# A change to a kernel

A Trainium2 kernel in Tile for eight cores. Each change is traced through the code before it is run; then its result is given, and at the end why.

## The inputs

From the reference program:

~~~python
kernel_name = 'mk_macaron_d1_jaxref_r8_adf06d'
~~~

The reference program's inputs, by name, type and shape, before any split over the cores:

~~~text
L0_attn_x: bfloat16 [4, 512, 256]
L0_attn_wq: bfloat16 [2048, 256]
L0_attn_wk: bfloat16 [512, 256]
L0_attn_wv: bfloat16 [512, 256]
L0_attn_wo: bfloat16 [256, 2048]
L0_attn_key_weights: bfloat16 [16]
L0_ffn_router_w: bfloat16 [256, 8]
L0_ffn_router_b: bfloat16 [8]
L0_ffn_expert_w: bfloat16 [8, 256, 256]
L0_ffn_expert_b: bfloat16 [8, 256]
L0_ffn_proj_w: bfloat16 [256, 256]
L0_ffn_proj_b: bfloat16 [256]
L0_ffn_norm_w: bfloat16 [256]
~~~

## The kernel

This version passes the check below.

~~~python
import numpy as np
import ml_dtypes
from concourse import mybir, bass
from concourse.libnrt import PhysicalAddress, get_dma_mask_from_physical, logical_to_physical_core_id
from concourse.kernels.custom_comms.operand import DstId, remote_transfer
ALL = ("core_a", "core_b", "hbm")
BF = mybir.dt.bfloat16
F32 = mybir.dt.float32
U32 = mybir.dt.uint32
ACT = mybir.ActivationFunctionType
ALU = mybir.AluOpType
PE, POOL, SP = mybir.EngineType.PE, mybir.EngineType.Pool, mybir.EngineType.SP
S, D, E, HD, NH = 512, 256, 8, 128, 16
SCALE = HD ** -0.5
def input_shard_spec():
    return {
        "L0_attn_x": (("core_a", "core_b"), None, None),
        "L0_attn_wq": (ALL, None),
        "L0_attn_wk": (("core_a", "core_b"), "hbm"),
        "L0_attn_wv": (("core_a", "core_b"), "hbm"),
        "L0_attn_wo": (None, ALL),
        "L0_attn_key_weights": (ALL,),
    }
def _tables():
    half = HD // 2
    inv = 1.0 / 10000.0 ** (np.arange(half, dtype=np.float32) / half)
    t = np.zeros((2, 128, 640), np.float32)
    for p in range(2):
        tok = np.concatenate([128 * j + 64 * p + np.arange(64) for j in range(4)]).astype(np.float32)
        ang = inv[:, None] * tok[None, :]
        c, s = np.cos(ang), np.sin(ang)
        t[p, :64, 0:256] = c
        t[p, 64:, 0:256] = c
        t[p, :64, 256:512] = s
        t[p, 64:, 256:512] = -s
        tri = (np.arange(64)[:, None] <= np.arange(64)[None, :]).astype(np.float32)
        oth = np.full((64, 64), float(p), np.float32)
        t[p, :64, 512:576], t[p, 64:, 512:576] = tri, oth
        t[p, :64, 576:640], t[p, 64:, 576:640] = oth, tri
    return t.astype(ml_dtypes.bfloat16)
def _consts():
    c = np.zeros((128, 136), np.float32)
    c[:, :128] = np.eye(128)
    c[:, 128:] = np.arange(8)[None, :]
    return c.astype(ml_dtypes.bfloat16)
def _phys(lg, node):
    return logical_to_physical_core_id(lg, node, trn_type="TRN2")
NARMS = 128 if [_phys(i, 0) for i in range(128)] == [_phys(i, 1) for i in range(128)] else 512
def kernel(tc, ins, outs):
    nc = tc.nc
    x, out = ins["L0_attn_x"], outs[0]
    V, A, G, T, SY = nc.vector, nc.scalar, nc.gpsimd, nc.tensor, nc.sync
    tabs = nc.inline_tensor(_tables(), name="ropemask")
    cons = nc.inline_tensor(_consts(), name="consts")
    import contextlib
    with contextlib.ExitStack() as st:
        cp = st.enter_context(tc.sbuf_pool(name="const", bufs=1))
        wp = st.enter_context(tc.sbuf_pool(name="work", bufs=2))
        pp = st.enter_context(tc.psum_pool(name="ps", bufs=1))
        def sb(shape, dt, name):
            return cp.tile(shape, dt, name=name)
        def ps(tag, bufs, dt=F32, n=512):
            return pp.tile([128, n], dt, name=tag, tag=tag, bufs=bufs)
        pid = SY.partition_id()
        par = SY.snap(pid & 1)
        wqn = sb([128, 2, 256], BF, "wqn")
        wkvn = sb([128, 256], BF, "wkvn")
        won = sb([128, 2, 256], BF, "won")
        kwb = sb([128, 2], BF, "kwb")
        con = sb([128, 136], BF, "con")
        xin = sb([128, 2, 256], BF, "xin")
        ew = sb([128, 2, 8, 256], BF, "ew")
        pw = sb([128, 2, 256], BF, "pw")
        rw = sb([128, 2, 8], BF, "rw")
        nw = sb([128, 256], BF, "nw")
        tab = sb([128, 640], BF, "tab")
        ident = con[:, 0:128]
        iota = con[:, 128:136]
        warm = sb([128, 512], BF, "warm")
        V.memset(warm[:], 0.0)
        brow = sb([128, 2312], BF, "brow")
        V.memset(brow[:, 0:2048], 0.0)
        V.memset(brow[:, 2048:2312], 0.0)
        ones = sb([128, 128], BF, "ones")
        V.memset(ones[:], 1.0)
        eb, pb, rb = brow[:, 0:2048], brow[:, 2048:2304], brow[:, 2304:2312]
        mhalf = sb([128, 1], F32, "mhalf")
        V.memset(mhalf[:], -0.5)
        xv = x[0].rearrange("(q j s i) d -> s q j i d", q=2, j=2, s=2)
        ewv = ins["L0_ffn_expert_w"].rearrange("e (h k) f -> k h e f", k=128)
        for q in range(2):
            SY.dma_start(out=xin[:, q, :], in_=xv[bass.ds(par, 1), q].rearrange("o j i d -> (o j) i d"))
        A.dma_start(out=con[:], in_=cons[:, :])
        for ih in range(2):
            G.dma_start(out=ew[:, ih, 0:4, :], in_=ewv[:, ih, 0:4, :])
            SY.dma_start(out=ew[:, ih, 4:8, :], in_=ewv[:, ih, 4:8, :])
        A.dma_start(out=rw[:], in_=ins["L0_ffn_router_w"].rearrange("(h k) e -> k h e", k=128))
        A.dma_start(out=eb[0:1, :], in_=ins["L0_ffn_expert_b"][:, :].rearrange("e f -> (e f)").unsqueeze(0))
        A.dma_start(out=rb[0:1, :], in_=ins["L0_ffn_router_b"][:].unsqueeze(0))
        A.dma_start(out=pb[0:1, :], in_=ins["L0_ffn_proj_b"][:].unsqueeze(0))
        A.dma_start(out=wqn[:], in_=ins["L0_attn_wq"].rearrange("(h p) i -> p h i", p=128))
        A.dma_start(out=kwb[:], in_=ins["L0_attn_key_weights"][:].partition_broadcast(128))
        SY.dma_start(out=pw[:], in_=ins["L0_ffn_proj_w"].rearrange("(h k) f -> k h f", k=128))
        A.dma_start(out=wkvn[:, 0:128], in_=ins["L0_attn_wk"][:, :])
        SY.dma_start(out=wkvn[:, 128:256], in_=ins["L0_attn_wv"][:, :])
        A.dma_start(out=won[:], in_=ins["L0_attn_wo"].rearrange("(h p) i -> p h i", p=128))
        SY.dma_start(out=nw[:], in_=ins["L0_ffn_norm_w"][:].partition_broadcast(128))
        SY.dma_start(out=tab[:], in_=tabs[bass.ds(par, 1), :, :].rearrange("o p f -> (o p) f"))
        nwh = sb([128, 256], BF, "nwh")
        epsc = sb([128, 2], F32, "epsc")
        V.memset(epsc[:, 0:1], 1e-5)
        V.memset(epsc[:, 1:2], 1e-6)
        pmh = sb([128, 2], F32, "pmh")
        V.memset(pmh[:, 0:1], 0.5)
        V.memset(pmh[:, 1:2], -0.5)
        prime = sb([128, 1], F32, "prime")
        A.activation(out=prime[:], in_=mhalf[:], func=ACT.Silu)
        idrep = sb([128, 128, 8], BF, "idrep")
        V.tensor_copy(idrep[:], ident.unsqueeze(2).to_broadcast([128, 128, 8]))
        wmine = sb([128, 1280], BF, "wmine")
        wall = sb([128, 8, 1280], BF, "wall")
        KK = sb([128, 2, 2, 2, 64, 4], BF, "KK")
        VV = sb([128, 2, 2, 4, 129], BF, "VV")
        fin = sb([128, 2, 2, 4, 256], BF, "fin")
        fs = sb([128, 2, 256], BF, "fs")
        V.memset(VV[:, :, :, :, 128:129], 1.0)
        class LN:
            def __init__(self, xa, dst, tag):
                self.xa, self.dst, self.tag = xa, dst, tag
            def stats(self):
                tag = self.tag
                stt = wp.tile([128, 6], F32, name="st" + tag, tag="st")
                V.bn_stats(stt[:], self.xa)
                self.mv = wp.tile([128, 2], F32, name="mv" + tag, tag="mv")
                V.bn_aggr(self.mv[:], stt[:])
                self.rs = wp.tile([128, 1], F32, name="rs" + tag, tag="rs")
                ve = wp.tile([128, 1], F32, name="ve" + tag, tag="ve")
                G.tensor_tensor(out=ve[:], in0=self.mv[:, 1:2], in1=epsc[:, 0:1], op=ALU.add)
                G.tensor_tensor(out=self.rs[:], in0=ve[:], in1=mhalf[:], op=ALU.pow)
            def norm(self):
                self.xn = wp.tile([128, 256], BF, name="xn" + self.tag, tag="xn")
                V.tensor_scalar(out=self.xn[:], in0=self.xa, scalar1=self.mv[:, 0:1], scalar2=self.rs[:],
                                op0=ALU.subtract, op1=ALU.mult)
            def tr(self):
                pt = ps("t", 1, BF, 1024)
                for ih in range(2):
                    T.transpose(pt[:, ih * 128:ih * 128 + 128], self.xn[:, ih * 128:ih * 128 + 128], ident)
                V.tensor_copy(self.dst, pt[:, 0:256].rearrange("p (h t) -> p h t", h=2))
        class FFN:
            def __init__(self, xa, xo, tag, bank):
                self.xa, self.xo, self.tag, self.bank = xa, xo, tag, bank
                self.xnT = self.t("xT", [2, 128], BF)
                self.ln = LN(xa, self.xnT[:], tag)
                self.ph = {}
            def t(self, n, shape, dt=F32):
                return wp.tile([128] + shape, dt, name=n + self.tag, tag=n)
            def rt(self):
                t = self.t
                self.py = ps(self.bank, 1)
                pl = self.py[:, 256:264]
                for ih in range(2):
                    T.matmul(pl, lhsT=self.xnT[:, ih, :], rhs=rw[:, ih, :], start=ih == 0, stop=False)
                T.matmul(pl, lhsT=ones[:], rhs=rb[:], start=False, stop=True)
                mx, mi, df, th, lg = t("mx", [8]), t("mi", [8], U32), t("df", [1]), t("th", [1]), t("lg", [8])
                V.tensor_copy(lg[:], pl)
                V.max(out=mx[:], in_=lg[:])
                V.tensor_tensor(out=df[:], in0=mx[:, 0:1], in1=mx[:, 1:2], op=ALU.subtract)
                V.max_index(out=mi[:], in_max=mx[:], in_values=lg[:])
                A.activation(out=th[:], in_=df[:], func=ACT.Tanh, scale=0.5)
                self.mf = t("mf", [2])
                V.tensor_copy(self.mf[:], mi[:, 0:2])
                self.th = th
            def rt2(self):
                t = self.t
                w2, wa, we = t("w2", [2]), t("wa", [2, 8]), t("we", [8], BF)
                V.tensor_scalar(out=w2[:], in0=pmh[:], scalar1=self.th[:], scalar2=0.5, op0=ALU.mult, op1=ALU.add)
                for k in range(2):
                    V.tensor_scalar(out=wa[:, k, :], in0=iota, scalar1=self.mf[:, k:k + 1], scalar2=w2[:, k:k + 1],
                                    op0=ALU.is_equal, op1=ALU.mult)
                V.tensor_tensor(out=we[:], in0=wa[:, 0, :], in1=wa[:, 1, :], op=ALU.add)
                self.Dg = t("D", [128, 8], BF)
                V.tensor_tensor(out=self.Dg[:], in0=idrep[:], in1=we[:].unsqueeze(1).to_broadcast([128, 128, 8]), op=ALU.mult)
            def pre(self, u):
                self.ph[u] = ps("b", 3)
                T.matmul(self.ph[u][:], lhsT=ones[:], rhs=eb[:, 512 * u:512 * u + 512], start=True, stop=False)
            def h(self, u):
                if u == 0:
                    self.S = self.t("S", [8, 256], BF)
                if u not in self.ph:
                    self.pre(u)
                ph = self.ph[u]
                for ih in range(2):
                    T.matmul(ph[:], lhsT=self.xnT[:, ih, :], rhs=ew[:, ih, 2 * u:2 * u + 2, :], start=False, stop=ih == 1)
                A.activation(out=self.S[:, 2 * u:2 * u + 2, :], in_=ph[:].rearrange("p (e f) -> p e f", e=2), func=ACT.Silu)
            def y0(self):
                py = self.py
                T.matmul(py[:, 0:256], lhsT=ones[:], rhs=pb[:], start=True, stop=False)
                for ih in range(2):
                    T.matmul(py[:, ih * 128:ih * 128 + 128], lhsT=self.xnT[:, ih, :], rhs=ident, start=False, stop=False)
            def comb(self):
                pc = ps("b", 3)
                for fh in range(2):
                    for e in range(8):
                        T.matmul(pc[:, fh * 128:fh * 128 + 128], lhsT=self.S[:, e, fh * 128:fh * 128 + 128], rhs=self.Dg[:, :, e],
                                 start=e == 0, stop=e == 7)
                self.cT = self.t("cT", [256], BF)
                A.copy(out=self.cT[:], in_=pc[:, 0:256])
            def proj(self):
                t, py = self.t, self.py
                for fh in range(2):
                    T.matmul(py[:, 0:256], lhsT=self.cT[:, fh * 128:fh * 128 + 128], rhs=pw[:, fh, :], start=False, stop=fh == 1)
                sq, ss, ms, self.rr = t("sq", [256]), t("ss", [1]), t("ms", [1]), t("rr", [1])
                A.activation(out=sq[:], in_=py[:, 0:256], func=ACT.Square, scale=1.0 / 16, accum_out=ss[:])
                G.tensor_tensor(out=ms[:], in0=ss[:], in1=epsc[:, 1:2], op=ALU.add)
                G.tensor_tensor(out=self.rr[:], in0=ms[:], in1=mhalf[:], op=ALU.pow)
            def fin(self):
                yn = self.t("yn", [256])
                V.scalar_tensor_tensor(out=yn[:], in0=self.py[:, 0:256], scalar=self.rr[:], in1=nwh[:], op0=ALU.mult, op1=ALU.mult)
                V.tensor_tensor(out=self.xo, in0=yn[:], in1=self.xa, op=ALU.add)
        x1 = sb([128, 2, 256], F32, "x1")
        x2 = sb([128, 2, 256], F32, "x2")
        xT2 = [sb([128, 2, 128], BF, "xT2%d" % q) for q in range(2)]
        Qs = [sb([128, 16, 128], BF, "Q%d" % q) for q in range(2)]
        PTs = [[sb([128, 2 + 2 * q, 4, 128], BF, "PT%d%d" % (q, i)) for i in range(4)] for q in range(2)]
        wqs = sb([128, 2, 256], BF, "wqs")
        for q in range(2):
            for t in PTs[q]:
                V.memset(t[:, 2 * q + 1, :, 0:64], 0.0)
        def prep1():
            for h in range(2):
                V.tensor_scalar(out=wqs[:, h, :], in0=wqn[:, h, :], scalar1=kwb[:, h:h + 1], scalar2=None, op0=ALU.mult)
            pt = ps("v", 2, BF, 1024)
            for ih in range(2):
                for h in range(2):
                    T.transpose(pt[:, ih * 256 + h * 128:ih * 256 + h * 128 + 128], wqs[:, h, ih * 128:ih * 128 + 128], ident)
                T.transpose(pt[:, 512 + ih * 128:640 + ih * 128], wkvn[:, ih * 128:ih * 128 + 128], ident)
            A.copy(out=wmine[:, 0:768], in_=pt[:, 0:768])
        def prep2():
            pt = ps("v", 2, BF, 1024)
            for hh in range(2):
                for oh in range(2):
                    T.transpose(pt[:, hh * 256 + oh * 128:hh * 256 + oh * 128 + 128], won[:, oh, hh * 128:hh * 128 + 128], ident)
            A.copy(out=wmine[:, 768:1280], in_=pt[:, 0:512])
        def rope(dst, src, q, tag, off):
            ta = wp.tile([128, 4, 128], BF, name="ra" + tag, tag="ra" + tag[3:])
            tb = wp.tile([128, 4, 128], BF, name="rb" + tag, tag="rb" + tag[3:])
            C = tab[:, q * 128:q * 128 + 128].unsqueeze(1).to_broadcast([128, 4, 128])
            for lo, hi in ((64, 0), (0, 64)):
                Sn = tab[hi:hi + 64, 256 + q * 128:384 + q * 128].unsqueeze(1).to_broadcast([64, 4, 128])
                off.tensor_tensor(out=tb[lo:lo + 64, :, :], in0=src[hi:hi + 64], in1=Sn, op=ALU.mult)
            off.tensor_tensor(out=ta[:], in0=src, in1=C, op=ALU.mult)
            for d, ix in dst:
                off.tensor_tensor(out=d, in0=ix(ta), in1=ix(tb), op=ALU.add)
        def par_ix(e):
            return lambda t: t[:].rearrange("p g (e i) -> p e g i", e=2)[:, e]
        krs, qrs = {}, {}
        def kproj(q):
            kr = wp.tile([128, 4, 128], BF, name="kr%d" % q, tag="kr")
            pk = ps("b", 3)
            for g in range(4):
                for ih in range(2):
                    T.matmul(pk[:, g * 128:g * 128 + 128], lhsT=wall[:, 2 * g + ih, 512:640], rhs=xT2[q][:, ih, :],
                             start=ih == 0, stop=ih == 1)
            A.copy(out=kr[:], in_=pk[:].rearrange("p (g t) -> p g t", g=4))
            krs[q] = kr
        def krope(q):
            rope([(KK[:, q, e, e].rearrange("p i g -> p g i"), par_ix(e)) for e in range(2)], krs[q][:], q, "k%d" % q, V)
        def vproj(q):
            pv = ps("b", 3)
            for ih in range(2):
                T.matmul(pv[:], lhsT=xT2[q][:, ih, :],
                         rhs=wall[:].rearrange("p (g h) c -> p h g c", h=2)[:, ih, :, 640:768], start=ih == 0, stop=ih == 1)
            for e in range(2):
                A.copy(out=VV[64 * e:64 * e + 64, q, e, :, 0:128],
                       in_=pv[64 * e:64 * e + 64, :].rearrange("p (g d) -> p g d", g=4))
        def exchange(q):
            for arm in tc.SwitchCoreId([POOL], n=NARMS):
                me, pp_ = arm.pa.phys, _phys(arm.logical ^ 1, arm.node_id_4 & 1)
                pa = PhysicalAddress.from_phys(pp_)
                full = get_dma_mask_from_physical(me, pp_)
                engs = [e for e in range(16) if full >> e & 1]
                parts = [sum(1 << e for e in engs[i::4]) for i in range(4)]
                tr = [(KK[:, q, 0, 0], KK[:, q, 0, 1]), (KK[:, q, 1, 1], KK[:, q, 1, 0]),
                      (VV[0:64, q, 0], VV[64:128, q, 0]), (VV[64:128, q, 1], VV[0:64, q, 1])]
                cc.remote_dma_fused([
                    remote_transfer(dst_ids=[DstId(rid=pa.rid, pnc=pa.pnc)], dma_engine_mask=m, remote_sem=s_kv[q].sem, src=a, dst=b)
                    for m, (a, b) in zip(parts, tr)])
        def exwait(q):
            cc.wait_inc(s_kv[q], 16, acquire=[KK[:, q], VV[:, q]])
        def qproj(q, g):
            qr = wp.tile([128, 4, 128], BF, name="qr", tag="qr", bufs=8)
            pq = ps("b", 3)
            for k in range(4):
                h = 4 * g + k
                for ih in range(2):
                    T.matmul(pq[:, k * 128:k * 128 + 128],
                             lhsT=wall[:, h // 2, ih * 256 + (h % 2) * 128:ih * 256 + (h % 2) * 128 + 128],
                             rhs=xT2[q][:, ih, :], start=ih == 0, stop=ih == 1)
            A.copy(out=qr[:], in_=pq[:].rearrange("p (g t) -> p g t", g=4))
            qrs[q, g] = qr
        def qrope(q, g, E=V):
            rope([(Qs[q][:, 4 * g:4 * g + 4, :], lambda t: t[:])], qrs[q, g][:], q, "q%d%d" % (q, g) + ("p" if E is G else ""), E)
        class Attn:
            def __init__(self, q):
                self.q, self.nj, self.On, self.OT = q, 2 + 2 * q, {}, {}
            def S(self, g, js=None):
                q, nj = self.q, self.nj
                PT = PTs[q][g]
                for j in js or list(range(2 * q, nj)) + list(range(2 * q)):
                    c0 = 64 if j == nj - 1 else 0
                    w = 128 - c0
                    pS = ps("b", 3)
                    T.matmul(pS[:, 0:4 * w], lhsT=KK[:, j // 2, j % 2, :, :, g].rearrange("p s i -> p (s i)"),
                             rhs=Qs[q][:, 4 * g:4 * g + 4, c0:128], start=True, stop=True)
                    A.activation(out=PT[:, j, :, c0:128], in_=pS[:, 0:4 * w].rearrange("p (h t) -> p h t", h=4),
                                 func=ACT.Exp, scale=SCALE)
                    if j >= 2 * q:
                        m = tab[:, 512 + 64 * (j % 2):576 + 64 * (j % 2)].unsqueeze(1).to_broadcast([128, 4, 64])
                        (G if q else V).tensor_tensor(out=PT[:, j, :, c0:c0 + 64], in0=PT[:, j, :, c0:c0 + 64], in1=m, op=ALU.mult)
            def P(self, g, hs=(0, 1)):
                PT, nj = PTs[self.q][g], self.nj
                if 0 in hs:
                    self.On[g] = wp.tile([128, 4, 128], BF, name="On", tag="On")
                On = self.On[g]
                for h2 in hs:
                    pv = ps("v", 2)
                    for k in range(2):
                        h = 2 * h2 + k
                        for j in range(nj):
                            T.matmul(pv[:, k * 129:k * 129 + 129], lhsT=PT[:, j, h, :],
                                     rhs=VV[:, j // 2, j % 2, g, :], start=j == 0, stop=j == nj - 1)
                    pvv = pv[:, 0:258].rearrange("p (h d) -> p h d", h=2)
                    rc = wp.tile([128, 2], F32, name="rc", tag="rc")
                    V.reciprocal(rc[:], pvv[:, :, 128])
                    V.tensor_tensor(out=On[:, 2 * h2:2 * h2 + 2, :], in0=pvv[:, :, 0:128],
                                    in1=rc[:].unsqueeze(2).to_broadcast([128, 2, 128]), op=ALU.mult)
            def T(self, g):
                pt = ps("t", 1, BF, 1024)
                for h in range(4):
                    T.transpose(pt[:, h * 128:h * 128 + 128], self.On[g][:, h, :], ident)
                OT = self.OT[g] = wp.tile([128, 4, 128], BF, name="OT", tag="OT")
                A.copy(out=OT[:], in_=pt[:, 0:512].rearrange("p (h t) -> p h t", h=4))
            def W(self, g):
                if g == 0:
                    self.po = ps("o", 1)
                for h in range(4):
                    hg = 4 * g + h
                    T.matmul(self.po[:, 0:256], lhsT=self.OT[g][:, h, :],
                             rhs=wall[:, hg // 2, 768 + (hg % 2) * 256:1024 + (hg % 2) * 256],
                             start=hg == 0, stop=hg == 15)
                if g == 3:
                    V.tensor_tensor(out=x2[:, self.q, :], in0=self.po[:, 0:256], in1=x1[:, self.q, :], op=ALU.add)
        def send(q):
            for arm in tc.SwitchCoreId([POOL], n=NARMS):
                rank = arm.logical % 8
                node = arm.node_id_4 & 1
                me, p0 = arm.pa.phys, _phys(arm.logical - rank, node)
                pa = PhysicalAddress.from_phys(p0)
                full = get_dma_mask_from_physical(me, p0)
                engs = [e for e in range(16) if full >> e & 1]
                r64 = 64 * (rank & 1)
                cc.remote_dma_fused([remote_transfer(
                    dst_ids=[DstId(rid=pa.rid, pnc=pa.pnc)], dma_engine_mask=sum(1 << e for e in engs[s::2]),
                    remote_sem=(s_f0, s_f1)[q].sem, src=fs[64 * s:64 * s + 64, q, :],
                    dst=fin[r64:r64 + 64, q, s, rank // 2, :]) for s in range(2)])
        st.enter_context(tc.manual_schedule(engines={PE, POOL, mybir.EngineType.Activation, mybir.EngineType.DVE}))
        a = [FFN(xin[:, q, :], x1[:, q, :], "a%d" % q, "yo"[q]) for q in range(2)]
        k = [LN(x1[:, q, :], xT2[q][:], "k%d" % q) for q in range(2)]
        t0, t1 = Attn(0), Attn(1)
        def warmup(n):
            pw_ = ps("v", 2)
            for _ in range(n):
                T.matmul(pw_[:], lhsT=warm[:, 0:128], rhs=warm[:], start=True, stop=True)
        warmup(14)
        a[0].ln.stats(); a[1].ln.stats()
        a[0].ln.norm(); a[0].ln.tr(); a[1].ln.norm(); a[0].pre(0); a[0].pre(1); a[0].rt()
        a[0].h(0); a[0].h(1); a[1].ln.tr(); a[0].rt2(); a[0].h(2); a[0].h(3); prep1(); a[1].rt(); a[0].y0(); prep2()
        cc = st.enter_context(tc.collective(replica_groups=[list(range(8))],
                                            shared_outs=[wall[:], KK[:], VV[:], fin[:]], sems=5))
        s_w, s_k0, s_k1, s_f0, s_f1 = cc.sems
        s_kv = (s_k0, s_k1)
        inc = cc.remote_dma_broadcast_einops(wall[:], wmine[:], remote_sem=s_w, repeat="R p f -> S p R f")
        V.tensor_scalar(out=nwh[:], in0=nw[:], scalar1=0.5, scalar2=None, op0=ALU.mult)
        a[0].comb(); a[1].rt2(); a[1].h(0); a[0].proj(); a[1].h(1); a[0].fin(); k[0].stats(); a[1].h(2); a[1].h(3)
        a[1].y0(); k[0].norm(); a[1].comb(); k[0].tr(); a[1].proj()
        cc.wait_inc(s_w, inc, acquire=[wall[:]])
        kproj(0); vproj(0); a[1].fin(); k[1].stats(); krope(0); qproj(0, 0)
        exchange(0)
        qproj(0, 1); k[1].norm(); k[1].tr(); qrope(0, 0); qproj(0, 2); qproj(0, 3); qrope(0, 1); kproj(1); vproj(1)
        exwait(0)
        t0.S(0); krope(1)
        exchange(1)
        qproj(1, 2); qproj(1, 3); t0.S(1); qrope(0, 2); qrope(1, 2, G); qrope(1, 3, G); t0.P(0); qproj(1, 0); t0.S(2); qrope(0, 3)
        t0.T(0); t0.P(1); qproj(1, 1); t0.S(3); qrope(1, 0); t0.W(0); t0.T(1); t0.P(2); qrope(1, 1)
        exwait(1)
        t1.S(0, [2, 3]); t0.W(1); t0.T(2); t0.P(3); t1.S(0, [0, 1]); t0.W(2); t1.S(1, [2, 3]); t0.T(3); t1.S(1, [0])
        t1.P(0, [0]); t0.W(3); t1.S(1, [1]); t1.P(0, [1])
        c = [FFN(x2[:, q, :], fs[:, q, :], "c%d" % q, "y") for q in range(2)]
        c[0].ln.stats(); t1.S(2, [2]); t1.T(0); t1.P(1, [0]); t1.S(2, [3]); c[0].ln.norm(); c[0].ln.tr(); t1.P(1, [1])
        t1.S(2, [0]); c[0].rt(); t1.W(0); t1.S(2, [1])
        t1.S(3, [2]); t1.T(1); t1.P(2, [0]); t1.S(3, [3]); c[0].rt2(); t1.P(2, [1]); t1.S(3, [0]); t1.W(1); t1.S(3, [1])
        c[0].h(0); t1.T(2); c[0].h(1); t1.P(3, [0]); c[0].h(2); t1.P(3, [1]); c[0].h(3); t1.W(2); t1.T(3); c[0].y0(); c[0].comb()
        c[1].pre(0); c[0].proj(); c[1].pre(1); t1.W(3)
        c[1].ln.stats(); c[0].fin()
        send(0)
        c[1].pre(2); warmup(6); c[1].ln.norm(); c[1].ln.tr(); c[1].rt()
        c[1].h(0); c[1].rt2(); c[1].h(1); c[1].h(2); c[1].h(3); c[1].y0(); c[1].comb(); c[1].proj(); c[1].fin()
        send(1)
        ov = out.rearrange("b (j p) d -> j p b d", p=128)
        for arm in tc.SwitchCoreId([POOL, SP, mybir.EngineType.Activation], n=NARMS):
            if arm.logical % 8:
                continue
            node = arm.node_id_4 & 1
            tot = sum(bin(get_dma_mask_from_physical(_phys(arm.logical + r, node), arm.pa.phys)).count("1") for r in range(8))
            for q in range(2):
                cc.wait_inc((s_f0, s_f1)[q], tot, acquire=[fin[:, q]])
                for s in range(2):
                    (SY, A)[s].dma_start(out=ov[2 * q + s], in_=fin[:, q, s])
~~~

## The check

Each version is built for the chip and then run in the instruction-level simulator with its race detector on. The run must end, and the outputs must be finite and agree with the reference within bounds. A version can fail by a data race, a semaphore race, a deadlock, NaN or inf, wrong values, a read of memory that it has not written, or a refusal by the build. The simulator fills memory that was never written with NaN and refuses most reads of bytes that still belong to an earlier tile. Tile gives a tile its slot at its first write; tiles of one tag take their slots in the order in which the code first writes them, while other ready work may be reordered; a deadlock over slots is found when the kernel is built.

## Change 1, to the kernel above

~~~diff
--- before.py
+++ after.py
@@ -12,6 +12,7 @@
 PE, POOL, SP = mybir.EngineType.PE, mybir.EngineType.Pool, mybir.EngineType.SP
 S, D, E, HD, NH = 512, 256, 8, 128, 16
 SCALE = HD ** -0.5
+LO, HI, NGOOD = 1e-25, 1e25, 128
 def input_shard_spec():
     return {
         "L0_attn_x": (("core_a", "core_b"), None, None),
@@ -38,6 +39,15 @@
         t[p, :64, 512:576], t[p, 64:, 512:576] = tri, oth
         t[p, :64, 576:640], t[p, 64:, 576:640] = oth, tri
     return t.astype(ml_dtypes.bfloat16)
+def _addmask():
+    m = np.zeros((2, 128, 4, 128), np.float32)
+    for p in range(2):
+        tok = np.concatenate([64 * p + np.arange(64), 128 + 64 * p + np.arange(64)])
+        for e in range(2):
+            owner = (p, 1 - p) if e == 0 else (1 - p, p)
+            key = np.concatenate([128 * e + 64 * o + np.arange(64) for o in owner])
+            m[p, :, 2 + e, :] = np.where(key[None, :] > tok[:, None], -3e38, 0.0)
+    return m.reshape(2, 128, 512).astype(ml_dtypes.bfloat16)
 def _consts():
     c = np.zeros((128, 136), np.float32)
     c[:, :128] = np.eye(128)
@@ -51,6 +61,7 @@
     x, out = ins["L0_attn_x"], outs[0]
     V, A, G, T, SY = nc.vector, nc.scalar, nc.gpsimd, nc.tensor, nc.sync
     tabs = nc.inline_tensor(_tables(), name="ropemask")
+    amks = nc.inline_tensor(_addmask(), name="addmask")
     cons = nc.inline_tensor(_consts(), name="consts")
     import contextlib
     with contextlib.ExitStack() as st:
@@ -74,6 +85,7 @@
         rw = sb([128, 2, 8], BF, "rw")
         nw = sb([128, 256], BF, "nw")
         tab = sb([128, 640], BF, "tab")
+        amk = sb([128, 512], BF, "amk")
         ident = con[:, 0:128]
         iota = con[:, 128:136]
         warm = sb([128, 512], BF, "warm")
@@ -106,6 +118,7 @@
         A.dma_start(out=won[:], in_=ins["L0_attn_wo"].rearrange("(h p) i -> p h i", p=128))
         SY.dma_start(out=nw[:], in_=ins["L0_ffn_norm_w"][:].partition_broadcast(128))
         SY.dma_start(out=tab[:], in_=tabs[bass.ds(par, 1), :, :].rearrange("o p f -> (o p) f"))
+        SY.dma_start(out=amk[:], in_=amks[bass.ds(par, 1), :, :].rearrange("o p f -> (o p) f"))
         nwh = sb([128, 256], BF, "nwh")
         epsc = sb([128, 2], F32, "epsc")
         V.memset(epsc[:, 0:1], 1e-5)
@@ -223,6 +236,8 @@
         Qs = [sb([128, 16, 128], BF, "Q%d" % q) for q in range(2)]
         PTs = [[sb([128, 2 + 2 * q, 4, 128], BF, "PT%d%d" % (q, i)) for i in range(4)] for q in range(2)]
         wqs = sb([128, 2, 256], BF, "wqs")
+        rcs = [sb([128, 16], F32, "rcs%d" % q) for q in range(2)]
+        cnt = sb([1, 2], mybir.dt.int32, "cnt")
         for q in range(2):
             for t in PTs[q]:
                 V.memset(t[:, 2 * q + 1, :, 0:64], 0.0)
@@ -330,10 +345,10 @@
                             T.matmul(pv[:, k * 129:k * 129 + 129], lhsT=PT[:, j, h, :],
                                      rhs=VV[:, j // 2, j % 2, g, :], start=j == 0, stop=j == nj - 1)
                     pvv = pv[:, 0:258].rearrange("p (h d) -> p h d", h=2)
-                    rc = wp.tile([128, 2], F32, name="rc", tag="rc")
-                    V.reciprocal(rc[:], pvv[:, :, 128])
+                    rc = rcs[self.q][:, 4 * g + 2 * h2:4 * g + 2 * h2 + 2]
+                    V.reciprocal(rc, pvv[:, :, 128])
                     V.tensor_tensor(out=On[:, 2 * h2:2 * h2 + 2, :], in0=pvv[:, :, 0:128],
-                                    in1=rc[:].unsqueeze(2).to_broadcast([128, 2, 128]), op=ALU.mult)
+                                    in1=rc.unsqueeze(2).to_broadcast([128, 2, 128]), op=ALU.mult)
             def T(self, g):
                 pt = ps("t", 1, BF, 1024)
                 for h in range(4):
@@ -350,6 +365,46 @@
                              start=hg == 0, stop=hg == 15)
                 if g == 3:
                     V.tensor_tensor(out=x2[:, self.q, :], in0=self.po[:, 0:256], in1=x1[:, self.q, :], op=ALU.add)
+        def check(q):
+            f1 = wp.tile([128, 16], F32, name="f1", tag="f1")
+            V.tensor_scalar(out=f1[:], in0=rcs[q][:], scalar1=LO, scalar2=None, op0=ALU.is_ge)
+            f2 = wp.tile([128, 16], F32, name="f2", tag="f2")
+            V.scalar_tensor_tensor(out=f2[:], in0=rcs[q][:], scalar=HI, in1=f1[:], op0=ALU.is_le, op1=ALU.mult)
+            f3 = wp.tile([128, 1], BF, name="f3", tag="f3")
+            V.tensor_reduce(out=f3[:], in_=f2[:], axis=mybir.AxisListType.X, op=ALU.min)
+            pn = ps("t", 1)
+            T.matmul(pn[0:1, 0:1], lhsT=f3[:], rhs=ones[:, 0:1], start=True, stop=True)
+            V.tensor_copy(cnt[0:1, q:q + 1], pn[0:1, 0:1])
+        def guard(q):
+            nk = 256 + 256 * q
+            good = nc.values_load(cnt[0:1, q:q + 1], engines=(PE, mybir.EngineType.Activation, mybir.EngineType.DVE),
+                                  min_val=0, max_val=128)
+            with tc.If(good < NGOOD):
+                V.tensor_copy(x2[:, q, :], x1[:, q, :])
+                pS, pv, pt = ps("v", 2), ps("v", 2), ps("t", 1, BF, 1024)
+                for h in range(16):
+                    g = h // 4
+                    def t(n, shape, dt=F32):
+                        return wp.tile([128] + shape, dt, name="g%s%d_%d" % (n, q, h), tag="g" + n, bufs=1)
+                    T.matmul(pS[:, 0:nk], lhsT=Qs[q][:, h, :],
+                             rhs=KK[:, 0:q + 1, :, :, :, g].rearrange("p j e s i -> p (j e) (s i)"), start=True, stop=True)
+                    sc, mx, nm, sm, ri = t("sc", [512]), t("mx", [1]), t("nm", [1]), t("sm", [1]), t("ri", [1])
+                    V.scalar_tensor_tensor(out=sc[:, 0:nk], in0=pS[:, 0:nk], scalar=SCALE, in1=amk[:, 512 - nk:512], op0=ALU.mult, op1=ALU.add)
+                    V.tensor_reduce(out=mx[:], in_=sc[:, 0:nk], axis=mybir.AxisListType.X, op=ALU.max)
+                    V.tensor_scalar(out=nm[:], in0=mx[:], scalar1=-1.0, scalar2=None, op0=ALU.mult)
+                    pr, pT, oT = t("pr", [512], BF), t("pT", [512], BF), t("oT", [128], BF)
+                    A.activation(out=pr[:, 0:nk], in_=sc[:, 0:nk], func=ACT.Exp, bias=nm[:], accum_out=sm[:])
+                    V.reciprocal(ri[:], sm[:])
+                    V.tensor_scalar(out=pr[:, 0:nk], in0=pr[:, 0:nk], scalar1=ri[:], scalar2=None, op0=ALU.mult)
+                    for j in range(nk // 128):
+                        T.transpose(pt[:, 128 * j:128 * j + 128], pr[:, 128 * j:128 * j + 128], ident)
+                    A.copy(out=pT[:, 0:nk], in_=pt[:, 0:nk])
+                    for j in range(nk // 128):
+                        T.matmul(pv[:, 0:128], lhsT=VV[:, j // 2, j % 2, g, 0:128], rhs=pT[:, 128 * j:128 * j + 128],
+                                 start=j == 0, stop=j == nk // 128 - 1)
+                    A.copy(out=oT[:], in_=pv[:, 0:128])
+                    T.matmul(pv[:, 256:512], lhsT=oT[:], rhs=wall[:, h // 2, 768 + (h % 2) * 256:1024 + (h % 2) * 256], start=True, stop=True)
+                    V.tensor_tensor(out=x2[:, q, :], in0=pv[:, 256:512], in1=x2[:, q, :], op=ALU.add)
         def send(q):
             for arm in tc.SwitchCoreId([POOL], n=NARMS):
                 rank = arm.logical % 8
@@ -395,12 +450,14 @@
         exwait(1)
         t1.S(0, [2, 3]); t0.W(1); t0.T(2); t0.P(3); t1.S(0, [0, 1]); t0.W(2); t1.S(1, [2, 3]); t0.T(3); t1.S(1, [0])
         t1.P(0, [0]); t0.W(3); t1.S(1, [1]); t1.P(0, [1])
+        check(0); guard(0)
         c = [FFN(x2[:, q, :], fs[:, q, :], "c%d" % q, "y") for q in range(2)]
         c[0].ln.stats(); t1.S(2, [2]); t1.T(0); t1.P(1, [0]); t1.S(2, [3]); c[0].ln.norm(); c[0].ln.tr(); t1.P(1, [1])
         t1.S(2, [0]); c[0].rt(); t1.W(0); t1.S(2, [1])
         t1.S(3, [2]); t1.T(1); t1.P(2, [0]); t1.S(3, [3]); c[0].rt2(); t1.P(2, [1]); t1.S(3, [0]); t1.W(1); t1.S(3, [1])
         c[0].h(0); t1.T(2); c[0].h(1); t1.P(3, [0]); c[0].h(2); t1.P(3, [1]); c[0].h(3); t1.W(2); t1.T(3); c[0].y0(); c[0].comb()
-        c[1].pre(0); c[0].proj(); c[1].pre(1); t1.W(3)
+        c[1].pre(0); c[0].proj(); c[1].pre(1); check(1); t1.W(3)
+        guard(1)
         c[1].ln.stats(); c[0].fin()
         send(0)
         c[1].pre(2); warmup(6); c[1].ln.norm(); c[1].ln.tr(); c[1].rt()
~~~

### Trace

1. The hunks in order. Constants `LO, HI, NGOOD`. `_addmask()` builds a [2,128,512] bf16 table. `amks` is the inline DRAM tensor and `amk` a [128,512] BF tile, loaded by a new `SY.dma_start`. Const tiles `rcs[0..1]` are [128,16] F32, and `cnt` is [1,2] int32. In `P`, the rotating tile `rc` becomes a slice of `rcs`. `check(q)` uses work tags f1, f2, f3, PSUM tag "t", and writes `cnt`. `guard(q)` holds a register load and a `tc.If` with tags g*, two "v" tiles and one "t" tile, and rewrites `x2`. The call sites are `check(0); guard(0)` after `t1.P(0, [1])`, `check(1)` before `t1.W(3)`, and `guard(1)` after it.

2. Mask load. `amks[bass.ds(par, 1), :, :].rearrange("o p f -> (o p) f")` gives [128,512], the shape of `amk`. `m` is (2,128,4,128), reshaped to (2,128,512). The value -3e38 is below bf16's finite maximum of about 3.39e38, so no inf is created. The only reader is inside the If, and that read follows a tracked write.

3. Are all 16 columns of `rcs` written before `check` reads them? The slice is `4 * g + 2 * h2 : +2`. g=0,h2=0 gives 0:2; g=1,h2=1 gives 6:8; g=3,h2=1 gives 14:16. For q=0, `t0.P(3)` is issued in the line before `check(0)`. For q=1, `t1.P(3, [1])` precedes `c[0].h(3)`, well before `check(1)`. Every column has one writer, and no NaN fill is left.

4. Does the slice change `P` itself? `pvv[:, :, 128]` is [128,2] and so is `rc`. `rc.unsqueeze(2).to_broadcast([128, 2, 128])` acts on an access pattern, as `tab[...]` slices already do. The same-engine read after write goes through tracked tiles, so Tile places the wait. Only `in0` is PSUM in the multiply, within the one-PSUM-input rule.

5. `check` operands. f1 = (r >= 1e-25); f2 = (r <= 1e25) * f1, all [128,16] in SBUF from partition 0. f3 is a min over 16 values of 0 or 1, stored in bf16 exactly. Could the builder object to a bf16 output of a reduce? The operation is min, which accumulates nothing and loses no bits here; the builder's own test is not in the printed lines, so some risk stays.

6. The count. `T.matmul(pn[0:1, 0:1], lhsT=f3[:], rhs=ones[:, 0:1])` has K=128, M=1, N=1 and both operands BF. It gives the number of good partitions, 128.0 if all are good. The copy to int32 `cnt[0:1, q:q+1]` is exact. The PSUM read covers only the element just written with `start=True`.

7. Slots of "t", one buffer. Before `check(0)` the last "t" tile is that of `t0.T(3)`, freed by its `A.copy`. Then `pn` is written, freed by the copy into `cnt`; then guard's `pt`; then the tile of `t1.T(0)`. For q=1 the order is `t1.T(3)`, `pn`, `pt`, then `c[1].ln.tr()`. Each predecessor's last reader is earlier in code, so no cycle arises.

8. Slots of "v", two buffers. Before `guard(0)` come the tiles of `t1.P(0,[0])` and `t1.P(0,[1])`, both read out by DVE earlier. Guard takes `pS`, then `pv`, first written in that order. `t1.P(1,[0])` follows. At `guard(1)` both `t1.P(3,...)` tiles are finished, and `warmup(6)` comes later. The bank total stays b3 + v2 + t1 + o1 + y1 = 8.

9. Do open accumulation groups suffer? At `guard(1)` the "b" banks hold `c[1].pre(0)` and `pre(1)` with `stop=False`. Guard's `start=True` matmuls hit only v and t banks, and a start clears bits only in its own bank, as the Trainium skill's PSUM page says. Within `pv`, the start on columns 256:512 clears the bits of 0:128, but that group has already ended. The next head begins with a start again.

10. Can the register load block for ever? PE, ACT and DVE each load `cnt`. That needs DVE's copy, which needs PE's `pn` matmul, which needs DVE's f3. On PE `pn` precedes the load; on DVE f1, f2, f3 and the copy precede it. ACT owes the chain only earlier work: its Exps and copies, including the "t" evacuation. For q=1, `check(1)` sits before `t1.W(3)`, whose OT was copied in `t1.T(3)`. All edges point backwards.

11. Engines inside the If: T, V and A only, exactly the set given to `values_load`. Pool and SP have no instruction there, so they need no value. How Tile balances semaphores over a branch not taken is not printed; Tile is documented as owning all semaphores, with the If as a discrete unit.

12. Which way does the branch go? Each row sum contains exp of its own key's score, which is positive, so the reciprocal lies in [1e-25, 1e25] unless a sum passes about e^57. With ordinary scores `cnt` is 128 and `128 < 128` is false, so x2 keeps `W(3)`'s result. `max_val=128` admits 128.

13. If it were taken, are the values right? For q=0, nk=256: rhs is [128, 2, 128], output 256 columns, mask columns 256:512, the two diagonal blocks. For q=1, nk=512, columns 0:256 are zero. KK's strides are i 4, s 256, e 512, j 1024, so `(j e)` and `(s i)` both merge. The key order own/other for e=0 and other/own for e=1 equals `owner`, and agrees with `exchange`. `x2` starts from `x1` and adds each head's [128,256] product.

14. Slots and operands there. Tags gsc, gmx and the rest have one buffer over 16 heads. For h=1, `sc` waits for h=0's reduce and Exp, both earlier; `pr` waits for h=0's transposes, also earlier. The scaled add reads PSUM once; bf16 transposes land at even 128-element offsets; 512 bf16 fits `pt`. Both legal and acyclic.

15. Remote data. `guard(0)` reads `KK[:, 0:1]` and `VV[:, 0]` after `exwait(0)`; `guard(1)` reads both halves after both waits; `wall` was acquired earlier. No send reads x2, so the rewrite meets no remote access. SBUF growth is a few KiB on a total far under the limit.

16. Weighing. No fault was found that the printed lines establish. The residual doubts are the bf16 reduce output and the branch under manual scheduling, both builder matters. The riskiest new access is the three-engine read of `cnt`, closed by the tracked `V.tensor_copy(cnt[0:1, q:q + 1], pn[0:1, 0:1])` issued before it. The forecast is that the version should pass.

Verdict before the run: it passes the check (chance of passing: 73 in 100).

### Result

The version passed the check.

## Why change 1 passed

A near version deadlocked:

~~~text
concourse.bass_interp.DeadlockException: Deadlock detected!
Tile b_2564 (needed by I-2562, BassTileConditionalBlock from kernel.py::382) is waiting for a slot of tag 'b' (without tag= or offset=, a tile's tag is its name) of pool 'ps' (bufs=3); only 2 of that tag's slots are held (by b_2523, b_2534), but this control-flow block can't start until as many are free as its body uses.
If the tiles on a line above must be live at the same time, raise bufs= for their tag or give some of them another tag.
Core 0, ins I-3061, InstBNStats from kernel.py::146 deadlocked waiting for instruction I-3059, InstTensorTensor from kernel.py::410 to complete in instruction I-3061
[cut]
~~~

From that version to this one:

~~~diff
--- before.py
+++ after.py
@@ -382,9 +382,9 @@
             with tc.If(good < NGOOD):
                 V.tensor_copy(x2[:, q, :], x1[:, q, :])
+                pS, pv, pt = ps("v", 2), ps("v", 2), ps("t", 1, BF, 1024)
                 for h in range(16):
                     g = h // 4
                     def t(n, shape, dt=F32):
                         return wp.tile([128] + shape, dt, name="g%s%d_%d" % (n, q, h), tag="g" + n, bufs=1)
-                    pS = ps("b", 3)
                     T.matmul(pS[:, 0:nk], lhsT=Qs[q][:, h, :],
                              rhs=KK[:, 0:q + 1, :, :, :, g].rearrange("p j e s i -> p (j e) (s i)"), start=True, stop=True)
@@ -397,16 +397,13 @@
                     V.reciprocal(ri[:], sm[:])
                     V.tensor_scalar(out=pr[:, 0:nk], in0=pr[:, 0:nk], scalar1=ri[:], scalar2=None, op0=ALU.mult)
-                    pt = ps("t", 1, BF, 1024)
                     for j in range(nk // 128):
                         T.transpose(pt[:, 128 * j:128 * j + 128], pr[:, 128 * j:128 * j + 128], ident)
                     A.copy(out=pT[:, 0:nk], in_=pt[:, 0:nk])
-                    pv = ps("v", 2)
                     for j in range(nk // 128):
                         T.matmul(pv[:, 0:128], lhsT=VV[:, j // 2, j % 2, g, 0:128], rhs=pT[:, 128 * j:128 * j + 128],
                                  start=j == 0, stop=j == nk // 128 - 1)
                     A.copy(out=oT[:], in_=pv[:, 0:128])
-                    pw_ = ps("v", 2)
-                    T.matmul(pw_[:, 0:256], lhsT=oT[:], rhs=wall[:, h // 2, 768 + (h % 2) * 256:1024 + (h % 2) * 256], start=True, stop=True)
-                    V.tensor_tensor(out=x2[:, q, :], in0=pw_[:, 0:256], in1=x2[:, q, :], op=ALU.add)
+                    T.matmul(pv[:, 256:512], lhsT=oT[:], rhs=wall[:, h // 2, 768 + (h % 2) * 256:1024 + (h % 2) * 256], start=True, stop=True)
+                    V.tensor_tensor(out=x2[:, q, :], in0=pv[:, 256:512], in1=x2[:, q, :], op=ALU.add)
         def send(q):
             for arm in tc.SwitchCoreId([POOL], n=NARMS):
~~~

The easiest place to break was slots held across `guard(1)`. `c[1].pre(0)` and `c[1].pre(1)` stand before it, and each opens a "b" tile with `stop=False`. Those two tiles are freed only after `c[1].h(0)` and `c[1].h(1)`, whose matmuls need `xnT`, made by `c[1].ln` from `x2`, which the body of the If rewrites.

The rule comes from the message: the block "can't start until as many are free as its body uses". The near version took `pS = ps("b", 3)` for each of 16 heads. With two of three "b" slots held (`b_2523`, `b_2534`, likely the two `pre` tiles), one was free, fewer than the body uses, so the block waited for tiles whose release needs the block's own result. The message's InstBNStats waiting for an InstTensorTensor is likely `c[1].ln.stats()` behind the guard's last add into `x2`.

Here `pS, pv, pt = ps("v", 2), ps("v", 2), ps("t", 1, BF, 1024)` asks for no "b" slot: two of "v" and one of "t". The earlier users of both tags, the tiles of `t1.P(3, ...)` and `pn`, have their last readers before the block, so the slots come free without it. `guard(0)` has no such `pre` tiles before it.

On a chip. No chip run of this version is shown, and a pass in the simulator leaves that open.

The trace in hindsight. Steps 7, 8 and 9 decided it: "v" and "t" drain before the guard, and the guard's matmuls "hit only v and t banks". Step 9 named the two held "b" tiles but asked only about accumulation bits; the rule that a block needs its slots free at the start was not stated.

Step 3 is false: "`t0.P(3)` is issued in the line before `check(0)`"; it is two lines before. Step 12 is false: "unless a sum passes about e^57"; a sum below 1e-25, about e^-57.6, also leaves the range, since its reciprocal exceeds 1e25, and positivity does not exclude that.

The pass settles the bf16 reduce output and the If under the manual schedule, which steps 5 and 16 left to the builder. Whether the branch was taken is not printed.

To carry over. When an If is added to a Tile kernel, list the pool tags from which its body takes new tiles and check, at the block's place in the code, that as many slots of each come free as the body uses, not counting a slot whose tile is held until after work that needs the block's result.
